# A change to a kernel

A Trainium2 kernel in raw Bass. Each change is traced through the code before it is run; then its result is given, and at the end why.

## The inputs

From the reference program:

~~~python
kernel_name = 'mk_sandwich_d1_jaxref_r8_49f40a'
~~~

The reference program's inputs, by name, type and shape:

~~~text
L0_attn_x: float32 [8, 512, 128]
L0_attn_w_qkv: float32 [128, 6144]
L0_attn_w_out: float32 [1024, 128]
L0_ffn_router_W: float32 [128, 15]
L0_ffn_router_b: float32 [15]
L0_ffn_sW1: float32 [128, 128]
L0_ffn_sb1: float32 [128]
L0_ffn_sW2: float32 [128, 128]
L0_ffn_sb2: float32 [128]
L0_ffn_eW1: float32 [15, 128, 128]
L0_ffn_eb1: float32 [15, 128]
L0_ffn_eW2: float32 [15, 128, 128]
L0_ffn_eb2: float32 [15, 128]
~~~

## The kernel

This version passes the check below. Parts that the changes do not touch are left out, as marked.

~~~python
import concourse.bass as bass
from concourse import mybir
from contextlib import ExitStack
P = 128
B, S, D = 8, 512, 128
H = 8
NT = S // P
E = 15
EA = E + 1
TOPK = 3
SCALE = float(D) ** -0.5
EPS = 1e-5
MASKED = -1e30
BIG = 3e38
F32 = mybir.dt.float32
F32R = mybir.dt.float32r
NORM_HEAD = 5
FFN_HEAD = 4
ROWS = [3, 2, 1, 0]
QKVS = dict(qu=0, ku=1, vu=2, q=3, k=4, v=5)
def castle_moe(nc, x, w_qkv, w_out, router_w, router_b, s_w1, s_b1, s_w2, s_b2, e_w1, e_b1, e_w2, e_b2, out):
    ALU, ACT, AX = mybir.AluOpType, mybir.ActivationFunctionType, mybir.AxisListType
    ctx = ExitStack()
    with ctx:
        def sb(name, shape, dt=F32):
            return ctx.enter_context(nc.sbuf_tensor(name, shape, dt))
        def sem(name):
            return ctx.enter_context(nc.semaphore(name))
        values = sb("values", [P, 2, NT, H * D])
        vu, vp = values[:, 0], values[:, 1]
# ... lines 31 to 50 left out
        ident, quarter = sb("ident", [P, P]), sb("quarter", [P, NT, P])
# ... lines 52 to 54 left out
        xn = sb("xn", [P, NT, D])
        xn_t, xn_hi, xn_lo = sb("xn_t", [P, S]), sb("xn_hi", [P, S], F32R), sb("xn_lo", [P, S], F32R)
# ... lines 57 to 62 left out
        normed, x1, x1n = sb("normed", [P, NT, D]), sb("x1", [P, NT, D]), sb("x1n", [P, NT, D])
# ... lines 64 to 68 left out
        cw, cw_t = sb("cw", [P, NT, EA]), sb("cw_t", [EA, S])
        hidden = [sb(f"hidden{n}", [P, S]) for n in range(2)]
        ffn, result = sb("ffn", [P, NT, D]), sb("result", [P, NT, D])
        bank = [ctx.enter_context(nc.psum_tensor(f"bank{n}", [P, 512], F32)) for n in range(8)]
        b_att, b_q, b_u, b_la = bank[0], bank[1], bank[2], bank[3]
        b_rows, b_pt = bank[4:6], bank[6:8]
        names = """w_loaded x_loaded ffn_loaded res_loaded consts_made stored
            wt_made wt_moved_a wt_moved_v prod_made prod_hi prod_lo wu_hi_made w1_hi_made splits_made b1_made b1_moved
            xn_ready xt_made xt_moved xhi_made xlo_made x1_ready val_made val_moved_a val_moved_v
            q_made u_made qhi_made qlo_made u_moved quku_made tanh_la la_made su_made tanh_made silu_made silu_masked
            row_made row_maxed row_exped inv_made row_normed pt_made pt_moved att_made att_moved atok_made
            stats_made mv_made var_ready rstd_ready x1n_ready normed_made yt_made yt_moved yhi_made ylo_made
            logits_made logits_shifted gates_exped route_step ties_ready ties_masked cw_ready cwt_made cwt_moved bias_made ffn_init
# ... lines 82 to 90 left out
        def _(sp):
            sp.dma_start(x_in[:, :, :], xv[0]).then_inc(s["x_loaded"], 16)
            for n in range(6):
                sp.dma_start(w_raw[:, n * 1024:(n + 1) * 1024], w_qkv[:, n * 1024:(n + 1) * 1024]).then_inc(s["w_loaded"], 16)
# ... lines 95 to 99 left out
            sp.dma_start(b1_raw[0:E, :], e_b1).then_inc(s["ffn_loaded"], 16)
            sp.dma_start(b1_raw[E:EA, :], s_b1.rearrange("(a n) -> a n", a=1)).then_inc(s["ffn_loaded"], 16)
            sp.dma_start(b2[0:E, :], e_b2).then_inc(s["ffn_loaded"], 16)
            sp.dma_start(b2[E:EA, :], s_b2.rearrange("(a n) -> a n", a=1)).then_inc(s["ffn_loaded"], 16)
            sp.dma_start(rw[:, :], router_w).then_inc(s["ffn_loaded"], 16)
            sp.dma_start(rb[:, :], router_b.partition_broadcast(P)).then_inc(s["stored"], 16)
            def batch(b, after, b_res):
                if after is not None:
                    sp.wait_ge(s["xn_ready"], b + 1)
                    sp.dma_start(x_in[:, :, :], xv[after]).then_inc(s["x_loaded"], 16)
                if b_res is not None:
                    sp.wait_ge(s["x1_ready"], b_res)
                sp.dma_start(x_res[:, :, :], xv[b]).then_inc(s["res_loaded"], 16)
                sp.wait_ge(s["result_ready"], b + 1)
                sp.dma_start(ov[b], result[:, :, :]).then_inc(s["stored"], 16)
# ... lines 115 to 120 left out
        def _(pool):
# ... lines 122 to 135 left out
            g.affine_select(out=lower[:, :, :], in_=lower[:, :, :], compare_op=ALU.is_gt, fill=0.0, base=0,
                            pattern=[[1, E], [-1, E]], channel_multiplier=0).then_inc(s["consts_made"], 1)
            def inv_sqrt(n):
                pool.wait_ge(s["var_ready"], n)
                g.tensor_tensor(rstd[:, :], var_eps[:, :], half_power[:, :], ALU.pow).then_inc(s["rstd_ready"], 1)
            def mask_silu(h):
                pool.reg_add(silu_count, silu_count, 1)
                pool.wait_ge(s["consts_made"], 8)
                pool.wait_ge(s["silu_made"], silu_count)
                g.affine_select(out=diag[h % 2], in_=diag[h % 2], compare_op=ALU.is_ge, fill=MASKED, base=0,
                                pattern=[[0, NT], [-1, P]], channel_multiplier=1).then_inc(s["silu_masked"], 1)
            def head(b, h, masks=True):
                for n, i in enumerate(ROWS):
                    pool.reg_add(row_count, row_count, 1)
                    pool.wait_ge(s["consts_made"], 8)
                    pool.wait_ge(s["inv_made"], row_count)
                    w = (i + 1) * P
                    g.tensor_scalar(probs[:, i, 0:w], probs[:, i, 0:w], row_inv[:, i:i + 1], 1.0,
                                    ALU.mult, ALU.mult).then_inc(s["row_normed"], 1)
                if masks:
                    mask_silu(h + 1)
            def mask_ties(b):
                pool.wait_ge(s["ties_ready"], b + 1)
                pairs = [P, NT, E, E]
                g.tensor_tensor(tied[:, :, :, :], ties[:, :, :].unsqueeze(2).to_broadcast(pairs),
                                lower[:, :, :].unsqueeze(1).to_broadcast(pairs), ALU.mult).then_inc(s["ties_masked"], 1)
            inv_sqrt(1)
            mask_silu(0)
            for h in range(FFN_HEAD + 1):
                head(0, h)
            with pool.Fori(0, B - 1) as b:
                for h in range(FFN_HEAD + 1, H):
                    head(b, h, masks=h < H - 1)
                    if h == NORM_HEAD:
                        inv_sqrt(4 * b + 2)
                mask_silu(0)
                inv_sqrt(4 * b + 3)
                for h in range(FFN_HEAD + 1):
                    head(b + 1, h)
                    if h == 0:
                        inv_sqrt(4 * b + 4)
                    if h == 2:
                        mask_ties(b)
                inv_sqrt(4 * b + 5)
            for h in range(FFN_HEAD + 1, H):
                head(B - 1, h, masks=h < H - 1)
            inv_sqrt(4 * B - 2)
            inv_sqrt(4 * B - 1)
            mask_ties(B - 1)
            inv_sqrt(4 * B)
        @block.tensor
        def _(pe):
            mm = nc.tensor.matmul
            def mm3(dst, a_hi, a_lo, c_hi, c_lo, start=True, stop=True):
                mm(dst, a_lo, c_hi, start=start, stop=False)
                mm(dst, a_hi, c_lo, start=False, stop=False)
                return mm(dst, a_hi, c_hi, start=False, stop=stop)
            def tile(t):
                return slice(t * P, (t + 1) * P)
            def transpose_x():
                for t in range(NT):
                    last = nc.tensor.transpose(b_q[:, tile(t)], xn[:, t, :], ident[:, :])
                last.then_inc(s["xt_made"], 1)
            def value_group(k, b):
                if k >= 2:
                    if k >= 10:
                        pe.wait_ge(s["val_moved_a"], 12 * b + k - 5)
                    elif k % 2 == 0:
                        pe.wait_ge(s["val_moved_a"], 12 * b + k // 2)
                    else:
                        pe.wait_ge(s["val_moved_v"], 4 * b + k // 2)
                hi, lo = ((wu_hi, wu_lo), (wv_hi, wv_lo))[k // 8]
                t, half = (k % 8) // 2, k % 2
                c = slice(half * 512, half * 512 + 512)
                mm3(b_rows[k % 2][:, :], xn_hi[:, tile(t)], xn_lo[:, tile(t)], hi[:, c], lo[:, c]).then_inc(s["val_made"], 1)
            def project_u(h):
                c = slice(h * D, (h + 1) * D)
                mm3(b_u[:, :], mu_hi[:, c], mu_lo[:, c], xn_hi[:, :], xn_lo[:, :]).then_inc(s["u_made"], 1)
            def project_q(h):
                c = slice(h * D, (h + 1) * D)
                mm3(b_q[:, :], mq_hi[:, c], mq_lo[:, c], xn_hi[:, :], xn_lo[:, :]).then_inc(s["q_made"], 1)
            def lookahead_logits(g1):
                pe.wait_ge(s["u_moved"], g1)
                if not isinstance(g1, int) or g1 > 1:
                    pe.wait_ge(s["silu_made"], g1 - 1)
                for t in range(NT):
                    last = mm(b_la[:, tile(t)], xn_t[:, tile(t)], qu_t[:, tile(t)], start=True, stop=True)
                last.then_inc(s["quku_made"], 1)
            def lookahead_sum(h, g1):
                pe.wait_ge(s["la_made"], g1)
                for t in range(NT):
                    last = mm(b_la[:, tile(t)], la_t[:, t, :], vu[:, t, h * D:(h + 1) * D], start=True, stop=True)
                last.then_inc(s["su_made"], 1)
            def score_row(n):
                i = ROWS[n]
                w = (i + 1) * P
                mm3(b_rows[n % 2][:, 0:w], q_hi[:, tile(i)], q_lo[:, tile(i)], xn_hi[:, 0:w], xn_lo[:, 0:w])\
                    .then_inc(s["row_made"], 1)
            def transpose_rows(rows, dst, signal=True):
                at = 0
                for i in rows:
                    for j in range(i + 1):
                        last = nc.tensor.transpose(dst[:, at:at + P], probs[:, i, tile(j)], ident[:, :])
                        at += P
                last.then_inc(s["pt_made"], 1)
            def attend(h, j):
                return mm(b_att[:, j * P:S], vp[:, j, h * D:(h + 1) * D], probs_t[h % 2][:, j, j * P:S],
                          start=(h == 0 and j == 0), stop=(h == H - 1 and j == NT - 1), skip_group_check=True)
            def hidden_layer(e):
                mm3(b_rows[e % 2][:, :], w1_hi[:, e, :], w1_lo[:, e, :], y_hi[:, :], y_lo[:, :]).then_inc(s["hid_made"], 1)
# ... lines 246 to 255 left out
            for k in range(10):
# ... lines 257 to 259 left out
                if k >= 4:
                    pe.wait_ge(s["wt_moved_a" if k % 2 == 0 else "wt_moved_v"], (k - 4) // 2 + 1)
                for n in range(4):
                    h = half * 4 + n
# ... lines 264 to 276 left out
                    k += 1
            pe.wait_ge(s["ffn_loaded"], 16 * 9)
            nc.tensor.transpose(bank[6][:, 0:EA], b1_raw[:, :], ident[0:EA, 0:EA]).then_inc(s["b1_made"], 1)
            def head(b, h, finishing=None):
                g0 = H * b + h
                pe.wait_ge(s["qlo_made"], g0 + 1)
                score_row(0)
                score_row(1)
                if h < H - 1:
                    lookahead_logits(g0 + 2)
                if h:
                    pe.wait_ge(s["pt_moved"], 3 * g0)
                    attend(h - 1, 0)
                if finishing is not None and h == 2:
                    router_logits(finishing)
                pe.wait_ge(s["row_maxed"], 4 * g0 + 1)
                score_row(2)
                pe.wait_ge(s["row_maxed"], 4 * g0 + 2)
                score_row(3)
                if h == H - 1 and not isinstance(b, int):
                    pe.wait_ge(s["xn_ready"], b + 2)
                    transpose_x()
                if h:
                    attend(h - 1, 1)
                if h < H - 1:
                    lookahead_sum(h + 1, g0 + 2)
                    project_q(h + 1)
                if finishing is not None and h == 2:
                    pe.wait_ge(s["logits_shifted"], finishing + 1)
                pe.wait_ge(s["row_normed"], 4 * g0 + 1)
                transpose_rows([3], b_pt[0])
                pe.wait_ge(s["row_normed"], 4 * g0 + 4)
                transpose_rows([2, 0], b_pt[1])
                if finishing is not None and h == 1:
                    transpose_x1n(finishing, b_u)
                late_u = finishing is not None and h == 1
                if h < H - 2 and not late_u:
                    project_u(h + 2)
                if h:
                    attend(h - 1, 2)
                    attend(h - 1, 3)
                pe.wait_ge(s["pt_moved"], 3 * g0 + 1)
                transpose_rows([1], b_pt[0])
                if late_u:
                    pe.wait_ge(s["ylo_made"], finishing + 1)
                    project_u(h + 2)
            def transpose_x1n(b, dst):
                pe.wait_ge(s["x1n_ready"], b + 1)
                for t in range(NT):
                    last = nc.tensor.transpose(dst[:, tile(t)], x1n[:, t, :], ident[:, :])
                last.then_inc(s["yt_made"], 1)
            def router_logits(b):
                pe.wait_ge(s["ylo_made"], b + 1)
                for t in range(NT):
                    c = slice(t * 16, t * 16 + E)
                    last = mm(b_u[:, c], y_t[:, tile(t)], rw[:, :], start=True, stop=True)
                last.then_inc(s["logits_made"], 1)
            def experts(b, projected=None):
                hidden_layer(0)
                hidden_layer(1)
                pe.wait_ge(s["cw_ready"], b + 1)
                if projected is not None:
                    pe.wait_ge(s["u_moved"], projected)
                for t in range(NT):
                    last = nc.tensor.transpose(b_u[0:EA, tile(t)], cw[:, t, :], ident[:, :])
                last.then_inc(s["cwt_made"], 1)
                pe.wait_ge(s["cwt_moved"], b + 1)
                for t in range(NT):
                    last = mm(b_pt[1][:, tile(t)], cw_t[:, tile(t)], b2[:, :], start=True, stop=True)
                last.then_inc(s["bias_made"], 1)
                for e in range(EA):
                    output_layer(b, e)
                    if e + 2 < EA:
                        hidden_layer(e + 2)
            def attend_last(b):
                pe.wait_ge(s["pt_moved"], 3 * (H * b + H))
                for j in range(NT):
                    last = attend(H - 1, j)
                last.then_inc(s["att_made"], 1)
            def attention_tokens(b):
                pe.wait_ge(s["att_moved"], b + 1)
                for t in range(NT):
                    last = nc.tensor.transpose(b_pt[0][:, tile(t)], att_t[:, tile(t)], ident[:, :])
                last.then_inc(s["atok_made"], 1)
            pe.wait_ge(s["xn_ready"], 1)
            pe.wait_ge(s["prod_lo"], 6)
            transpose_x()
# ... lines 364 to 366 left out
                value_group(k, 0)
            project_u(0)
            project_q(0)
            lookahead_logits(1)
            for k in range(8, 12):
                value_group(k, 0)
            lookahead_sum(0, 1)
            project_u(1)
            for k in range(12, 16):
                value_group(k, 0)
            pe.wait_ge(s["val_moved_a"], 12)
            for h in range(FFN_HEAD + 1):
                head(0, h)
            with pe.Fori(0, B - 1) as b:
                for h in range(FFN_HEAD + 1, H):
                    head(b, h)
                pe.wait_ge(s["xlo_made"], b + 2)
                for k in range(4):
                    value_group(k, b + 1)
                attend_last(b)
                project_u(0)
                value_group(4, b + 1)
                project_q(0)
                value_group(5, b + 1)
                lookahead_logits(H * b + H + 1)
                value_group(6, b + 1)
                value_group(7, b + 1)
                attention_tokens(b)
                value_group(8, b + 1)
                lookahead_sum(0, H * b + H + 1)
                project_u(1)
                for k in range(9, 16):
                    value_group(k, b + 1)
                pe.wait_ge(s["val_moved_a"], 12 * b + 24)
                for h in range(FFN_HEAD):
                    head(b + 1, h, finishing=b)
                experts(b, H * (b + 1) + FFN_HEAD + 2)
                head(b + 1, FFN_HEAD)
            for h in range(FFN_HEAD + 1, H):
                head(B - 1, h)
            attend_last(B - 1)
            attention_tokens(B - 1)
            transpose_x1n(B - 1, b_u)
            router_logits(B - 1)
            experts(B - 1)
        @block.scalar
        def _(act):
            a = nc.scalar.activation
            def move_x(n):
                act.wait_ge(s["xt_made"], n)
                a(xn_t[:, :], b_q[:, :], ACT.Copy).then_inc(s["xt_moved"], 1)
                a(xn_hi[:, :], b_q[:, :], ACT.Copy).then_inc(s["xhi_made"], 1)
            def move_values(k, made):
                act.wait_ge(s["val_made"], made)
                t, half = (k % 8) // 2, k % 2
                a((vu, vp)[k // 8][:, t, half * 512:half * 512 + 512], b_rows[half][:, :], ACT.Copy).then_inc(s["val_moved_a"], 1)
            def move_u(g1):
                act.wait_ge(s["u_made"], g1)
                a(qu_t[:, :], b_u[:, :], ACT.Copy).then_inc(s["u_moved"], 1)
            def q_high(g1):
                act.wait_ge(s["q_made"], g1)
                a(q_hi[:, :], b_q[:, :], ACT.Copy).then_inc(s["qhi_made"], 1)
            def tanh_logits(g1):
                act.wait_ge(s["quku_made"], g1)
                a(b_la[:, :], b_la[:, :], ACT.Tanh, scale=0.5).then_inc(s["tanh_la"], 1)
            def tanh_sums(g1):
                act.wait_ge(s["su_made"], g1)
                a(tanh_su[:, :, :], b_la[:, :].rearrange("p (t q) -> p t q", t=NT), ACT.Tanh, scale=-1.0)\
                    .then_inc(s["tanh_made"], 1)
            for k in range(0, 10, 2):
                act.wait_ge(s["wt_made"], k + 1)
                a(w_t[:, k // 2, 0:512], bank[k % 4][:, :], ACT.Copy).then_inc(s["wt_moved_a"], 1)
            for k in range(6):
                act.wait_ge(s["prod_made"], k + 1)
                hi = prod_dst[products[k // 2][0]][0]
                a(hi[:, (k % 2) * 512:(k % 2) * 512 + 512], bank[k][:, :], ACT.Copy,
                  scale=1.0 if k >= 4 else SCALE).then_inc(s["prod_hi"], 1)
            act.wait_ge(s["w_loaded"], 16 * 7)
            a(wu_hi[:, :], w_raw[:, 2048:3072], ACT.Copy).then_inc(s["wu_hi_made"], 1)
            act.wait_ge(s["ffn_loaded"], 16 * 9)
            a(w1_hi[:, :, :], w1_raw, ACT.Copy).then_inc(s["w1_hi_made"], 1)
            act.wait_ge(s["b1_made"], 1)
            a(b1[:, :], bank[6][:, 0:EA], ACT.Copy).then_inc(s["b1_moved"], 1)
            move_x(1)
            act.wait_ge(s["splits_made"], 3)
            def head(b, h, finishing=None):
                g0 = H * b + h
                for n, i in enumerate(ROWS):
                    act.wait_ge(s["row_maxed"], 4 * g0 + n + 1)
                    w = (i + 1) * P
                    a(probs[:, i, 0:w], probs[:, i, 0:w], ACT.Exp, bias=neg_max[:, i:i + 1], scale=-1.0,
                      accum_out=row_sum[:, i:i + 1]).then_inc(s["row_exped"], 1)
                    if n == 0 and h < H - 1:
                        tanh_logits(g0 + 2)
                if h < H - 1:
                    tanh_sums(g0 + 2)
                    q_high(g0 + 2)
                elif not isinstance(b, int):
                    move_x(b + 2)
                if finishing is not None and h == 2:
                    exp_gates(finishing)
                late_u = finishing is not None and h == 1
                for n, rows in enumerate(([3], [2, 0], [1])):
                    if n == 2 and late_u:
                        move_x1n(finishing, b_u)
                    elif n == 2 and h < H - 2:
                        move_u(g0 + 3)
                    act.wait_ge(s["pt_made"], 3 * g0 + n + 1)
                    at = 0
                    for i in rows:
                        last = a(probs_t[h % 2][:, 0:i + 1, i * P:(i + 1) * P],
                                 b_pt[n % 2][:, at:at + (i + 1) * P].rearrange("p (j q) -> p j q", q=P), ACT.Copy)
                        at += (i + 1) * P
                    last.then_inc(s["pt_moved"], 1)
                if late_u:
                    move_u(g0 + 3)
            def move_x1n(b, src):
                act.wait_ge(s["yt_made"], b + 1)
                a(y_t[:, :], src[:, :], ACT.Copy).then_inc(s["yt_moved"], 1)
                a(y_hi[:, :], src[:, :], ACT.Copy).then_inc(s["yhi_made"], 1)
            def exp_gates(b):
                act.wait_ge(s["logits_shifted"], b + 1)
                a(gates[:, :, :], logits[:, :, :], ACT.Exp).then_inc(s["gates_exped"], 1)
            def relu(b, e):
                act.wait_ge(s["hid_made"], EA * b + e + 1)
                a(hidden[e % 2][:, :], b_rows[e % 2][:, :], ACT.Relu, bias=b1[:, e:e + 1]).then_inc(s["hid_ready"], 1)
            def experts(b):
                relu(b, 0)
                relu(b, 1)
                act.wait_ge(s["cwt_made"], b + 1)
                a(cw_t[:, :], b_u[0:EA, :], ACT.Copy).then_inc(s["cwt_moved"], 1)
                for e in range(2, EA):
                    relu(b, e)
            for k in range(0, 8, 2):
                move_values(k, k + 1)
            move_u(1)
            q_high(1)
            tanh_logits(1)
            for k in range(8, 12):
                move_values(k, k + 1)
            tanh_sums(1)
            move_u(2)
            for k in range(12, 16):
                move_values(k, k + 1)
            for h in range(FFN_HEAD + 1):
                head(0, h)
            with act.Fori(0, B - 1) as b:
                for h in range(FFN_HEAD + 1, H):
                    head(b, h)
                v0 = 16 * b + 17
                move_values(0, v0)
                move_values(2, v0 + 2)
                move_u(H * b + H + 1)
                move_values(4, v0 + 4)
# ... lines 521 to 525 left out
                move_u(H * b + H + 2)
                for k in range(9, 16):
                    move_values(k, v0 + k)
                for h in range(FFN_HEAD):
                    head(b + 1, h, finishing=b)
                experts(b)
                head(b + 1, FFN_HEAD)
            for h in range(FFN_HEAD + 1, H):
                head(B - 1, h)
            move_x1n(B - 1, b_u)
            exp_gates(B - 1)
            experts(B - 1)
        @block.vector
        def _(dve):
# ... lines 540 to 543 left out
            dve.reg_mov(row_count, 0)
            def norm_stats(tiles):
                for t in range(NT):
                    last = v.bn_stats(stats[:, t, :], tiles[t])
                last.then_inc(s["stats_made"], 1)
                dve.reg_add(norm_count, norm_count, 1)
                dve.wait_ge(s["consts_made"], 8)
                dve.wait_ge(s["stats_made"], norm_count)
                for t in range(NT):
                    last = v.bn_aggr(mv[:, t, :], stats[:, t, :])
                last.then_inc(s["mv_made"], 1)
                dve.wait_ge(s["mv_made"], norm_count)
                v.tensor_scalar(var_eps[:, :], mv[:, :, 1], EPS, None, ALU.add).then_inc(s["var_ready"], 1)
            def normalise(n, dst, tiles):
                dve.wait_ge(s["rstd_ready"], n)
                for t in range(NT):
                    last = v.tensor_scalar(dst[:, t, :], tiles[t], mv[:, t, 0:1], rstd[:, t:t + 1],
                                           ALU.subtract, ALU.mult)
                return last
            def low_part(dst, src, hi):
                return v.tensor_tensor(dst, src, hi.bitcast(F32), ALU.subtract)
            def x_low(n):
                dve.wait_ge(s["xhi_made"], n)
                low_part(xn_lo[:, :], b_q[:, :], xn_hi[:, :]).then_inc(s["xlo_made"], 1)
            def move_values(k, made):
                dve.wait_ge(s["val_made"], made)
                t = (k % 8) // 2
                v.tensor_copy((vu, vp)[k // 8][:, t, 512:1024], b_rows[1][:, :]).then_inc(s["val_moved_v"], 1)
            def q_low(g1):
                dve.wait_ge(s["qhi_made"], g1)
                low_part(q_lo[:, :], b_q[:, :], q_hi[:, :]).then_inc(s["qlo_made"], 1)
            def lookahead(g1):
                dve.wait_ge(s["tanh_la"], g1)
                v.scalar_tensor_tensor(la_t[:, :, :], b_la[:, :].rearrange("p (t q) -> p t q", t=NT), 1.0,
                                       quarter[:, :, :], ALU.add, ALU.mult).then_inc(s["la_made"], 1)
            def silu(g1, h):
                dve.wait_ge(s["tanh_made"], g1)
                v.scalar_tensor_tensor(diag[h % 2], tanh_su[:, :, :], 1.0, b_la[:, :].rearrange("p (t q) -> p t q", t=NT),
                                       ALU.subtract, ALU.mult).then_inc(s["silu_made"], 1)
            dve.wait_ge(s["x_loaded"], 16)
            dve.wait_ge(s["consts_made"], 8)
            x_tiles = [x_in[:, t, :] for t in range(NT)]
            norm_stats(x_tiles)
            normalise(1, xn, x_tiles).then_inc(s["xn_ready"], 1)
            for k in range(1, 10, 2):
                dve.wait_ge(s["wt_made"], k + 1)
                v.tensor_copy(w_t[:, k // 2, 512:1024], bank[k % 4][:, :]).then_inc(s["wt_moved_v"], 1)
            for k in range(6):
                dve.wait_ge(s["prod_hi"], k + 1)
# ... lines 593 to 602 left out
            def max_row(n, h):
                i = ROWS[n]
                w = (i + 1) * P
                dve.reg_add(row_count, row_count, 1)
                dve.wait_ge(s["consts_made"], 8)
                dve.wait_ge(s["row_made"], row_count)
                v.tensor_tensor_reduce(out=probs[:, i, 0:w], in0=b_rows[n % 2][:, 0:w], in1=neg_silu[h % 2][:, i, 0:w],
                                       scale=-1.0, scalar=BIG, op0=ALU.add, op1=ALU.min,
                                       accum_out=neg_max[:, i:i + 1]).then_inc(s["row_maxed"], 1)
            def invert_sum(n, g0):
                i = ROWS[n]
                dve.wait_ge(s["row_exped"], 4 * g0 + n + 1)
                v.reciprocal(row_inv[:, i:i + 1], row_sum[:, i:i + 1]).then_inc(s["inv_made"], 1)
            def head(b, h, finishing=None, finished=None):
                g0 = H * b + h
                dve.wait_ge(s["silu_masked"], g0 + 1)
                max_row(0, h)
                max_row(1, h)
                invert_sum(0, g0)
                if h < H - 1:
                    lookahead(g0 + 2)
                invert_sum(1, g0)
                max_row(2, h)
                max_row(3, h)
                invert_sum(2, g0)
                invert_sum(3, g0)
                if h == NORM_HEAD and not isinstance(b, int):
                    dve.wait_ge(s["x_loaded"], 16 * b + 32)
                    norm_stats(x_tiles)
                if h == NORM_HEAD + 1 and not isinstance(b, int):
                    normalise(4 * b + 2, xn, x_tiles).then_inc(s["xn_ready"], 1)
                if finishing is not None and h == 0:
                    dve.wait_ge(s["x1_ready"], finishing + 1)
                    norm_stats(x1_tiles)
                if finishing is not None and h == 1:
                    normalise(4 * finishing + 4, x1n, x1_tiles).then_inc(s["x1n_ready"], 1)
                if finishing is not None and h == 2:
                    shift_logits(finishing)
                if finished is not None:
                    norm_stats(ffn_tiles)
                if h < H - 1:
                    silu(g0 + 2, h + 1)
                    q_low(g0 + 2)
                    if finishing is not None and h == 1:
                        x1n_low(finishing, b_u)
                elif not isinstance(b, int):
                    x_low(b + 2)
                if finishing is not None and h == 2:
                    route_softmax(finishing)
                    compare_gates()
                if finishing is not None and h == 3:
                    choose_experts(finishing)
                if finished is not None:
                    finish(finished, 4 * finished + 5)
            def x1n_low(b, src):
                dve.wait_ge(s["yhi_made"], b + 1)
                low_part(y_lo[:, :], src[:, :], y_hi[:, :]).then_inc(s["ylo_made"], 1)
            wide, pairs = [P, NT, E], [P, NT, E, E]
            dve.reg_mov(step_count, 0)
            def step(ins):
                ins.then_inc(s["route_step"], 1)
                dve.reg_add(step_count, step_count, 1)
                dve.wait_ge(s["consts_made"], 8)
                dve.wait_ge(s["route_step"], step_count)
            def shift_logits(b):
                dve.wait_ge(s["stored"], 16)
                dve.wait_ge(s["logits_made"], b + 1)
                raw = b_u[:, 0:NT * 16].rearrange("p (t e) -> p t e", t=NT)[:, :, 0:E]
                step(v.tensor_tensor(logits[:, :, :], raw, rb[:, :].unsqueeze(1).to_broadcast(wide), ALU.add))
                step(v.tensor_reduce(top[:, :], logits[:, :, :], AX.X, ALU.max))
                v.tensor_tensor(logits[:, :, :], logits[:, :, :], top[:, :].unsqueeze(2).to_broadcast(wide), ALU.subtract)\
                    .then_inc(s["logits_shifted"], 1)
            def route_softmax(b):
                dve.wait_ge(s["gates_exped"], b + 1)
                step(v.tensor_reduce(route_sum[:, :], gates[:, :, :], AX.X, ALU.add))
                step(v.reciprocal(route_inv[:, :], route_sum[:, :]))
                step(v.tensor_tensor(gates[:, :, :], gates[:, :, :], route_inv[:, :].unsqueeze(2).to_broadcast(wide), ALU.mult))
            def compare_gates():
                for t in range(NT):
                    last = v.max(top8[:, t, :], gates[:, t, :])
                step(last)
                kth = top8[:, :, TOPK - 1:TOPK].to_broadcast(wide)
                v.tensor_tensor(above[:, :, :], gates[:, :, :], kth, ALU.is_gt)
                step(v.tensor_tensor(ties[:, :, :], gates[:, :, :], kth, ALU.is_equal))
                v.tensor_reduce(n_above[:, :], above[:, :, :], AX.X, ALU.add).then_inc(s["ties_ready"], 1)
            def choose_experts(b):
                dve.wait_ge(s["ties_masked"], b + 1)
                step(v.tensor_reduce(rank[:, :, :], tied[:, :, :, :], AX.X, ALU.add))
                step(v.tensor_tensor(rank[:, :, :], rank[:, :, :], n_above[:, :].unsqueeze(2).to_broadcast(wide), ALU.add))
                step(v.scalar_tensor_tensor(ties[:, :, :], rank[:, :, :], float(TOPK), ties[:, :, :], ALU.is_lt, ALU.mult))
                step(v.tensor_tensor(ties[:, :, :], ties[:, :, :], above[:, :, :], ALU.add))
                v.tensor_tensor(cw[:, :, 0:E], ties[:, :, :], gates[:, :, :], ALU.mult).then_inc(s["cw_ready"], 1)
            def experts(b):
                dve.wait_ge(s["bias_made"], b + 1)
                v.tensor_copy(ffn[:, :, :], b_pt[1][:, :].rearrange("p (t n) -> p t n", t=NT)).then_inc(s["ffn_init"], 1)
                dve.wait_ge(s["ffn_init"], b + 1)
                for e in range(EA):
                    dve.wait_ge(s["ye_made"], EA * b + e + 1)
                    if e:
                        dve.wait_ge(s["ye_added"], EA * b + e)
                    for t in range(NT):
                        last = v.scalar_tensor_tensor(ffn[:, t, :], b_pt[e % 2][:, t * P:(t + 1) * P], cw[:, t, e:e + 1],
                                                      ffn[:, t, :], ALU.mult, ALU.add)
                    last.then_inc(s["ye_added"], 1)
                dve.wait_ge(s["ye_added"], EA * b + EA)
            def finish(b, n):
                normalise(n, normed, ffn_tiles).then_inc(s["normed_made"], 1)
                dve.wait_ge(s["normed_made"], 2 * b + 2)
                dve.wait_ge(s["stored"], 16 * b + 16)
                v.tensor_tensor(result[:, :, :], normed[:, :, :], x1[:, :, :], ALU.add).then_inc(s["result_ready"], 1)
            def move_attention(b):
                dve.wait_ge(s["att_made"], b + 1)
                v.tensor_copy(att_t[:, :], b_att[:, :]).then_inc(s["att_moved"], 1)
            def add_attention(b, n):
                normalise(n, normed, att_tiles).then_inc(s["normed_made"], 1)
                dve.wait_ge(s["res_loaded"], 16 * b + 16)
                dve.wait_ge(s["normed_made"], 2 * b + 1)
                v.tensor_tensor(x1[:, :, :], normed[:, :, :], x_res[:, :, :], ALU.add).then_inc(s["x1_ready"], 1)
            att_tiles = [b_pt[0][:, t * P:(t + 1) * P] for t in range(NT)]
            x1_tiles = [x1[:, t, :] for t in range(NT)]
            ffn_tiles = [ffn[:, t, :] for t in range(NT)]
            for k in range(1, 8, 2):
                move_values(k, k + 1)
            q_low(1)
            lookahead(1)
            silu(1, 0)
            for h in range(FFN_HEAD + 1):
                head(0, h)
            with dve.Fori(0, B - 1) as b:
                for h in range(FFN_HEAD + 1, H):
                    head(b, h)
                v0 = 16 * b + 17
                move_values(1, v0 + 1)
                move_values(3, v0 + 3)
                move_attention(b)
                move_values(5, v0 + 5)
                q_low(H * b + H + 1)
                lookahead(H * b + H + 1)
                move_values(7, v0 + 7)
                silu(H * b + H + 1, 0)
                dve.wait_ge(s["atok_made"], b + 1)
                norm_stats(att_tiles)
                add_attention(b, 4 * b + 3)
                for h in range(FFN_HEAD):
                    head(b + 1, h, finishing=b)
                experts(b)
                head(b + 1, FFN_HEAD, finished=b)
            for h in range(FFN_HEAD + 1, H):
                head(B - 1, h)
            last_b = B - 1
            move_attention(last_b)
            dve.wait_ge(s["atok_made"], last_b + 1)
            norm_stats(att_tiles)
            add_attention(last_b, 4 * last_b + 2)
            dve.wait_ge(s["x1_ready"], last_b + 1)
            norm_stats(x1_tiles)
            normalise(4 * last_b + 3, x1n, x1_tiles).then_inc(s["x1n_ready"], 1)
            x1n_low(last_b, b_u)
            shift_logits(last_b)
# ... lines 762 to 767 left out
_INS = ["x", "w_qkv", "w_out", "router_W", "router_b", "sW1", "sb1", "sW2", "sb2", "eW1", "eb1", "eW2", "eb2"]
def kernel(**inputs):
# ... lines 770 to 774 left out
    for n in _INS:
        a = np.ascontiguousarray(inputs[("L0_attn_" if n in _INS[:3] else "L0_ffn_") + n])
        arrays[f"in_{n}"] = a
        args.append(nc.dram_tensor(f"in_{n}", a.shape, F32, kind="ExternalInput").ap())
    args.append(nc.dram_tensor("out", (B, S, D), F32, kind="ExternalOutput").ap())
# ... lines 780 to 782 left out
~~~

## The check

Each version is built for the chip and then run in the instruction-level simulator with its race detector on. The run must end, and the outputs must be finite and agree with the reference within bounds. A version can fail by a data race, a semaphore race, a deadlock, NaN or inf, wrong values, a read of memory that it has not written, or a refusal by the build. The simulator fills memory that was never written with NaN and refuses most reads of bytes that still belong to an earlier tile.

## Change 1, to the kernel above

~~~diff
--- before.py
+++ after.py
@@ -14,8 +14,8 @@
 BIG = 3e38
 F32 = mybir.dt.float32
 F32R = mybir.dt.float32r
-NORM_HEAD = 5
 FFN_HEAD = 4
+LOOP_HEAD = 6
 ROWS = [3, 2, 1, 0]
 QKVS = dict(qu=0, ku=1, vu=2, q=3, k=4, v=5)
 def castle_moe(nc, x, w_qkv, w_out, router_w, router_b, s_w1, s_b1, s_w2, s_b2, e_w1, e_b1, e_w2, e_b2, out):
@@ -72,6 +72,10 @@
         bank = [ctx.enter_context(nc.psum_tensor(f"bank{n}", [P, 512], F32)) for n in range(8)]
         b_att, b_q, b_u, b_la = bank[0], bank[1], bank[2], bank[3]
         b_rows, b_pt = bank[4:6], bank[6:8]
+        VALUES_V = [1, 3, 5, 7]
+        VALUES_A = [k for k in range(16) if k not in VALUES_V]
+        def value_bank(k):
+            return (bank[4], bank[5], bank[7])[(k + 2) % 3]
         names = """w_loaded x_loaded ffn_loaded res_loaded consts_made stored
             wt_made wt_moved_a wt_moved_v prod_made prod_hi prod_lo wu_hi_made w1_hi_made splits_made b1_made b1_moved
             xn_ready xt_made xt_moved xhi_made xlo_made x1_ready val_made val_moved_a val_moved_v
@@ -161,23 +165,24 @@
                                 lower[:, :, :].unsqueeze(1).to_broadcast(pairs), ALU.mult).then_inc(s["ties_masked"], 1)
             inv_sqrt(1)
             mask_silu(0)
-            for h in range(FFN_HEAD + 1):
+            for h in range(LOOP_HEAD):
                 head(0, h)
             with pool.Fori(0, B - 1) as b:
-                for h in range(FFN_HEAD + 1, H):
+                for h in range(LOOP_HEAD, H):
                     head(b, h, masks=h < H - 1)
-                    if h == NORM_HEAD:
+                    if h == H - 2:
                         inv_sqrt(4 * b + 2)
+                inv_sqrt(4 * b + 3)
                 mask_silu(0)
-                inv_sqrt(4 * b + 3)
-                for h in range(FFN_HEAD + 1):
+                for h in range(LOOP_HEAD):
                     head(b + 1, h)
                     if h == 0:
                         inv_sqrt(4 * b + 4)
                     if h == 2:
                         mask_ties(b)
-                inv_sqrt(4 * b + 5)
-            for h in range(FFN_HEAD + 1, H):
+                    if h == FFN_HEAD:
+                        inv_sqrt(4 * b + 5)
+            for h in range(LOOP_HEAD, H):
                 head(B - 1, h, masks=h < H - 1)
             inv_sqrt(4 * B - 2)
             inv_sqrt(4 * B - 1)
@@ -197,17 +202,18 @@
                     last = nc.tensor.transpose(b_q[:, tile(t)], xn[:, t, :], ident[:, :])
                 last.then_inc(s["xt_made"], 1)
             def value_group(k, b):
-                if k >= 2:
-                    if k >= 10:
-                        pe.wait_ge(s["val_moved_a"], 12 * b + k - 5)
-                    elif k % 2 == 0:
-                        pe.wait_ge(s["val_moved_a"], 12 * b + k // 2)
-                    else:
-                        pe.wait_ge(s["val_moved_v"], 4 * b + k // 2)
+                if k >= 3:
+                    wait_values(k - 3, b)
                 hi, lo = ((wu_hi, wu_lo), (wv_hi, wv_lo))[k // 8]
                 t, half = (k % 8) // 2, k % 2
                 c = slice(half * 512, half * 512 + 512)
-                mm3(b_rows[k % 2][:, :], xn_hi[:, tile(t)], xn_lo[:, tile(t)], hi[:, c], lo[:, c]).then_inc(s["val_made"], 1)
+                mm3(value_bank(k)[:, :], xn_hi[:, tile(t)], xn_lo[:, tile(t)], hi[:, c], lo[:, c])\
+                    .then_inc(s["val_made"], 1)
+            def wait_values(k, b):
+                if k in VALUES_V:
+                    pe.wait_ge(s["val_moved_v"], 4 * b + VALUES_V.index(k) + 1)
+                else:
+                    pe.wait_ge(s["val_moved_a"], 12 * b + VALUES_A.index(k) + 1)
             def project_u(h):
                 c = slice(h * D, (h + 1) * D)
                 mm3(b_u[:, :], mu_hi[:, c], mu_lo[:, c], xn_hi[:, :], xn_lo[:, :]).then_inc(s["u_made"], 1)
@@ -280,7 +286,11 @@
             def head(b, h, finishing=None):
                 g0 = H * b + h
                 pe.wait_ge(s["qlo_made"], g0 + 1)
+                if h == 0:
+                    wait_values(13, b)
                 score_row(0)
+                if h == 0:
+                    wait_values(14, b)
                 score_row(1)
                 if h < H - 1:
                     lookahead_logits(g0 + 2)
@@ -298,6 +308,8 @@
                     transpose_x()
                 if h:
                     attend(h - 1, 1)
+                if finishing is not None and h == 1:
+                    transpose_x1n(finishing, b_u)
                 if h < H - 1:
                     lookahead_sum(h + 1, g0 + 2)
                     project_q(h + 1)
@@ -306,20 +318,19 @@
                 pe.wait_ge(s["row_normed"], 4 * g0 + 1)
                 transpose_rows([3], b_pt[0])
                 pe.wait_ge(s["row_normed"], 4 * g0 + 4)
+                if h == 0:
+                    wait_values(15, b)
                 transpose_rows([2, 0], b_pt[1])
-                if finishing is not None and h == 1:
-                    transpose_x1n(finishing, b_u)
-                late_u = finishing is not None and h == 1
-                if h < H - 2 and not late_u:
+                if h < H - 2 and not (finishing is not None and h == 1):
                     project_u(h + 2)
                 if h:
                     attend(h - 1, 2)
                     attend(h - 1, 3)
+                if finishing is not None and h == 1:
+                    pe.wait_ge(s["ylo_made"], finishing + 1)
+                    project_u(h + 2)
                 pe.wait_ge(s["pt_moved"], 3 * g0 + 1)
                 transpose_rows([1], b_pt[0])
-                if late_u:
-                    pe.wait_ge(s["ylo_made"], finishing + 1)
-                    project_u(h + 2)
             def transpose_x1n(b, dst):
                 pe.wait_ge(s["x1n_ready"], b + 1)
                 for t in range(NT):
@@ -331,15 +342,13 @@
                     c = slice(t * 16, t * 16 + E)
                     last = mm(b_u[:, c], y_t[:, tile(t)], rw[:, :], start=True, stop=True)
                 last.then_inc(s["logits_made"], 1)
-            def experts(b, projected=None):
+            def experts(b):
+                pe.wait_ge(s["cw_ready"], b + 1)
+                for t in range(NT):
+                    last = nc.tensor.transpose(b_q[0:EA, tile(t)], cw[:, t, :], ident[:, :])
+                last.then_inc(s["cwt_made"], 1)
                 hidden_layer(0)
                 hidden_layer(1)
-                pe.wait_ge(s["cw_ready"], b + 1)
-                if projected is not None:
-                    pe.wait_ge(s["u_moved"], projected)
-                for t in range(NT):
-                    last = nc.tensor.transpose(b_u[0:EA, tile(t)], cw[:, t, :], ident[:, :])
-                last.then_inc(s["cwt_made"], 1)
                 pe.wait_ge(s["cwt_moved"], b + 1)
                 for t in range(NT):
                     last = mm(b_pt[1][:, tile(t)], cw_t[:, tile(t)], b2[:, :], start=True, stop=True)
@@ -370,17 +379,18 @@
             lookahead_logits(1)
             for k in range(8, 12):
                 value_group(k, 0)
+            wait_values(7, 0)
             lookahead_sum(0, 1)
             project_u(1)
             for k in range(12, 16):
                 value_group(k, 0)
-            pe.wait_ge(s["val_moved_a"], 12)
-            for h in range(FFN_HEAD + 1):
+            for h in range(LOOP_HEAD):
                 head(0, h)
             with pe.Fori(0, B - 1) as b:
-                for h in range(FFN_HEAD + 1, H):
+                for h in range(LOOP_HEAD, H):
                     head(b, h)
                 pe.wait_ge(s["xlo_made"], b + 2)
+                pe.wait_ge(s["pt_moved"], 3 * (H * b + H) - 1)
                 for k in range(4):
                     value_group(k, b + 1)
                 attend_last(b)
@@ -393,16 +403,19 @@
                 value_group(7, b + 1)
                 attention_tokens(b)
                 value_group(8, b + 1)
+                wait_values(6, b + 1)
+                wait_values(7, b + 1)
                 lookahead_sum(0, H * b + H + 1)
                 project_u(1)
                 for k in range(9, 16):
                     value_group(k, b + 1)
-                pe.wait_ge(s["val_moved_a"], 12 * b + 24)
                 for h in range(FFN_HEAD):
                     head(b + 1, h, finishing=b)
-                experts(b, H * (b + 1) + FFN_HEAD + 2)
-                head(b + 1, FFN_HEAD)
-            for h in range(FFN_HEAD + 1, H):
+                pe.wait_ge(s["qlo_made"], H * (b + 1) + FFN_HEAD + 1)
+                experts(b)
+                for h in range(FFN_HEAD, LOOP_HEAD):
+                    head(b + 1, h)
+            for h in range(LOOP_HEAD, H):
                 head(B - 1, h)
             attend_last(B - 1)
             attention_tokens(B - 1)
@@ -419,7 +432,7 @@
             def move_values(k, made):
                 act.wait_ge(s["val_made"], made)
                 t, half = (k % 8) // 2, k % 2
-                a((vu, vp)[k // 8][:, t, half * 512:half * 512 + 512], b_rows[half][:, :], ACT.Copy).then_inc(s["val_moved_a"], 1)
+                a((vu, vp)[k // 8][:, t, half * 512:half * 512 + 512], value_bank(k)[:, :], ACT.Copy).then_inc(s["val_moved_a"], 1)
             def move_u(g1):
                 act.wait_ge(s["u_made"], g1)
                 a(qu_t[:, :], b_u[:, :], ACT.Copy).then_inc(s["u_moved"], 1)
@@ -458,6 +471,8 @@
                       accum_out=row_sum[:, i:i + 1]).then_inc(s["row_exped"], 1)
                     if n == 0 and h < H - 1:
                         tanh_logits(g0 + 2)
+                if finishing is not None and h == 1:
+                    move_x1n(finishing, b_u)
                 if h < H - 1:
                     tanh_sums(g0 + 2)
                     q_high(g0 + 2)
@@ -465,11 +480,8 @@
                     move_x(b + 2)
                 if finishing is not None and h == 2:
                     exp_gates(finishing)
-                late_u = finishing is not None and h == 1
                 for n, rows in enumerate(([3], [2, 0], [1])):
-                    if n == 2 and late_u:
-                        move_x1n(finishing, b_u)
-                    elif n == 2 and h < H - 2:
+                    if n == 2 and h < H - 2:
                         move_u(g0 + 3)
                     act.wait_ge(s["pt_made"], 3 * g0 + n + 1)
                     at = 0
@@ -478,8 +490,6 @@
                                  b_pt[n % 2][:, at:at + (i + 1) * P].rearrange("p (j q) -> p j q", q=P), ACT.Copy)
                         at += (i + 1) * P
                     last.then_inc(s["pt_moved"], 1)
-                if late_u:
-                    move_u(g0 + 3)
             def move_x1n(b, src):
                 act.wait_ge(s["yt_made"], b + 1)
                 a(y_t[:, :], src[:, :], ACT.Copy).then_inc(s["yt_moved"], 1)
@@ -491,11 +501,9 @@
                 act.wait_ge(s["hid_made"], EA * b + e + 1)
                 a(hidden[e % 2][:, :], b_rows[e % 2][:, :], ACT.Relu, bias=b1[:, e:e + 1]).then_inc(s["hid_ready"], 1)
             def experts(b):
-                relu(b, 0)
-                relu(b, 1)
                 act.wait_ge(s["cwt_made"], b + 1)
-                a(cw_t[:, :], b_u[0:EA, :], ACT.Copy).then_inc(s["cwt_moved"], 1)
-                for e in range(2, EA):
+                a(cw_t[:, :], b_q[0:EA, :], ACT.Copy).then_inc(s["cwt_moved"], 1)
+                for e in range(EA):
                     relu(b, e)
             for k in range(0, 8, 2):
                 move_values(k, k + 1)
@@ -508,10 +516,10 @@
             move_u(2)
             for k in range(12, 16):
                 move_values(k, k + 1)
-            for h in range(FFN_HEAD + 1):
+            for h in range(LOOP_HEAD):
                 head(0, h)
             with act.Fori(0, B - 1) as b:
-                for h in range(FFN_HEAD + 1, H):
+                for h in range(LOOP_HEAD, H):
                     head(b, h)
                 v0 = 16 * b + 17
                 move_values(0, v0)
@@ -529,8 +537,9 @@
                 for h in range(FFN_HEAD):
                     head(b + 1, h, finishing=b)
                 experts(b)
-                head(b + 1, FFN_HEAD)
-            for h in range(FFN_HEAD + 1, H):
+                for h in range(FFN_HEAD, LOOP_HEAD):
+                    head(b + 1, h)
+            for h in range(LOOP_HEAD, H):
                 head(B - 1, h)
             move_x1n(B - 1, b_u)
             exp_gates(B - 1)
@@ -568,7 +577,7 @@
             def move_values(k, made):
                 dve.wait_ge(s["val_made"], made)
                 t = (k % 8) // 2
-                v.tensor_copy((vu, vp)[k // 8][:, t, 512:1024], b_rows[1][:, :]).then_inc(s["val_moved_v"], 1)
+                v.tensor_copy((vu, vp)[k // 8][:, t, 512:1024], value_bank(k)[:, :]).then_inc(s["val_moved_v"], 1)
             def q_low(g1):
                 dve.wait_ge(s["qhi_made"], g1)
                 low_part(q_lo[:, :], b_q[:, :], q_hi[:, :]).then_inc(s["qlo_made"], 1)
@@ -621,39 +630,39 @@
                 invert_sum(0, g0)
                 if h < H - 1:
                     lookahead(g0 + 2)
+                elif not isinstance(b, int):
+                    normalise(4 * b + 2, xn, x_tiles).then_inc(s["xn_ready"], 1)
+                if finishing is not None and h == 1:
+                    normalise(4 * finishing + 4, x1n, x1_tiles).then_inc(s["x1n_ready"], 1)
                 invert_sum(1, g0)
                 max_row(2, h)
                 max_row(3, h)
                 invert_sum(2, g0)
                 invert_sum(3, g0)
-                if h == NORM_HEAD and not isinstance(b, int):
-                    dve.wait_ge(s["x_loaded"], 16 * b + 32)
-                    norm_stats(x_tiles)
-                if h == NORM_HEAD + 1 and not isinstance(b, int):
-                    normalise(4 * b + 2, xn, x_tiles).then_inc(s["xn_ready"], 1)
+                if finishing is not None and h == 1:
+                    x1n_low(finishing, b_u)
+                if finishing is not None and h == 2:
+                    shift_logits(finishing)
+                if finishing is not None and h == 3:
+                    choose_experts(finishing)
+                if h < H - 1:
+                    silu(g0 + 2, h + 1)
+                    q_low(g0 + 2)
+                elif not isinstance(b, int):
+                    x_low(b + 2)
                 if finishing is not None and h == 0:
                     dve.wait_ge(s["x1_ready"], finishing + 1)
                     norm_stats(x1_tiles)
-                if finishing is not None and h == 1:
-                    normalise(4 * finishing + 4, x1n, x1_tiles).then_inc(s["x1n_ready"], 1)
-                if finishing is not None and h == 2:
-                    shift_logits(finishing)
-                if finished is not None:
-                    norm_stats(ffn_tiles)
-                if h < H - 1:
-                    silu(g0 + 2, h + 1)
-                    q_low(g0 + 2)
-                    if finishing is not None and h == 1:
-                        x1n_low(finishing, b_u)
-                elif not isinstance(b, int):
-                    x_low(b + 2)
                 if finishing is not None and h == 2:
                     route_softmax(finishing)
                     compare_gates()
-                if finishing is not None and h == 3:
-                    choose_experts(finishing)
-                if finished is not None:
+                if finished is not None and h == FFN_HEAD:
+                    norm_stats(ffn_tiles)
+                if finished is not None and h == FFN_HEAD + 1:
                     finish(finished, 4 * finished + 5)
+                if h == H - 2 and not isinstance(b, int):
+                    dve.wait_ge(s["x_loaded"], 16 * b + 32)
+                    norm_stats(x_tiles)
             def x1n_low(b, src):
                 dve.wait_ge(s["yhi_made"], b + 1)
                 low_part(y_lo[:, :], src[:, :], y_hi[:, :]).then_inc(s["ylo_made"], 1)
@@ -726,10 +735,10 @@
             q_low(1)
             lookahead(1)
             silu(1, 0)
-            for h in range(FFN_HEAD + 1):
+            for h in range(LOOP_HEAD):
                 head(0, h)
             with dve.Fori(0, B - 1) as b:
-                for h in range(FFN_HEAD + 1, H):
+                for h in range(LOOP_HEAD, H):
                     head(b, h)
                 v0 = 16 * b + 17
                 move_values(1, v0 + 1)
@@ -739,15 +748,16 @@
                 q_low(H * b + H + 1)
                 lookahead(H * b + H + 1)
                 move_values(7, v0 + 7)
-                silu(H * b + H + 1, 0)
                 dve.wait_ge(s["atok_made"], b + 1)
                 norm_stats(att_tiles)
+                silu(H * b + H + 1, 0)
                 add_attention(b, 4 * b + 3)
                 for h in range(FFN_HEAD):
                     head(b + 1, h, finishing=b)
                 experts(b)
-                head(b + 1, FFN_HEAD, finished=b)
-            for h in range(FFN_HEAD + 1, H):
+                for h in range(FFN_HEAD, LOOP_HEAD):
+                    head(b + 1, h, finished=b)
+            for h in range(LOOP_HEAD, H):
                 head(B - 1, h)
             last_b = B - 1
             move_attention(last_b)
~~~

### Trace

1. Hunks in diff order.
- Constants: `NORM_HEAD` goes and `LOOP_HEAD = 6` arrives.
- `value_bank`: value groups rotate over banks 7, 4, 5; `VALUES_V`/`VALUES_A` give indices.
- Pool: loop split at 6; `inv_sqrt(4b+2)` after head 6, `4b+3` before `mask_silu(0)`, `4b+5` after head 4.
- PE: `wait_values`; waits for 13, 14, 15 in head 0; x1n transposes and late `project_u` earlier in head 1; `cw` transposes go to `b_q`; extra waits on `pt_moved`, `qlo_made`, values 6 and 7.
- ACT: value banks, earlier `move_x1n`, `move_u` uniform, `cw_t` from `b_q` before the relus.
- DVE: value bank, norm placement, att stats before `silu`, `finish` in head 5.

2. Value banks. `(k+2) % 3` gives k=0→7, 1→4, 2→5, 3→7, and 13→4, 14→5, 15→7. `VALUES_A` is 0,2,4,6,8..15, twelve entries. Thus `wait_values(13, 0)` is `val_moved_a >= 10`, 14 is 11, 15 is 12; V counts reach 4 per batch. Each group k waits for mover k-3, the preceding user of its bank. ACT and DVE both address `value_bank(k)`, so the moved bank matches the written one.

3. First use of bank 7 in the prologue. The printed weight moves use banks 0–3, products 0–5, `b1` bank 6. Banks 4 and 5 held products; `prod_lo >= 6` precedes the groups. Lines 364–366 are left out, but nothing printed puts earlier data in bank 7.

4. Does group 0 in the loop overwrite transposes still being copied from bank 7? Head 7 has g0 = 8b+7, and its second move gives `pt_moved` = 3(8b+7)+2 = 24b+23. The new wait is `3 * (H * b + H) - 1` = 24b+23, exact. For groups 1 and 2, banks 4 and 5 were read by `max_row(2)` and `max_row(3)`; PE has passed `row_normed >= 4*g0+4`, which follows `row_maxed`. Closed.

5. The blanket wait `val_moved_a, 12*b+24` is removed. In head 0, `score_row(0)` writes bank 4 after value 13, `score_row(1)` bank 5 after 14, and `transpose_rows([2, 0], b_pt[1])` bank 7 after 15. `vp` is first read by `attend(0, 0)` in head 1, after the wait for 15. `vu` is read by `lookahead_sum(0, ...)`: in the loop 6 and 7 are awaited; in the prologue group 9 already waits for 6 and group 10 for 7. No early read.

6. Can the value chain lock up? Prologue PE groups 8–11 need movers 5, 6, 7, 8: DVE moves 1, 3, 5, 7 first, and ACT moves 8 after `tanh_logits(1)`, which PE has enabled. Group 12 needs 9, which ACT moves before `tanh_sums(1)`. In the loop, group 8 needs V move 5, after `move_attention`, itself after `attend_last`. ACT lines 521–525 are left out and unchanged; the visible waits make no cycle.

7. Norm order and counts. For b=0, `norm_stats(x_tiles)` at the end of head 6 is number 2, attention 3, x1 after head 0 is 4, ffn after head 4 is 5. Trip b=1 starts at 6 = 4·1+2. At b=6 the last is 29, then the epilogue uses 30, 31, 32, as Pool's `4*B-2`, `4*B-1`, `4*B`. Each stats call is followed by its own `normalise` before `mv` is rewritten.

8. Does a Pool wait block the DVE that feeds it? Head 6 on DVE does `silu` for head 7 before `norm_stats`; Pool masks it, then does `inv_sqrt(4b+2)`, and DVE's head 7 normalise waits on that alone. At the seam DVE does attention stats, `silu`, then `add_attention`; Pool does `inv_sqrt(4b+3)`, then `mask_silu(0)`: same order. Head 0 and head 4 both have `silu` before stats, matching Pool's `head` before `inv_sqrt`. No cycle.

9. `x_in` and stores. `finish` at head 5 raises `result_ready`; the SP loop then passes to the next batch and, with `xn_ready` b+2 from head 7 of the previous trip, reloads `x_in`. DVE waits for `x_loaded` at the end of head 6, after `finish`. Had it come before, there would be a cycle; it does not. `finish` reads `x1` before the next `add_attention` writes it.

10. Head 7 x path. `xn_ready` now comes before `invert_sum(1)`. PE waits for it after `score_row(3)`, whose `row_maxed >= 4*g0+2` comes from `max_row(1)`, before normalise. `transpose_x` writes `b_q`, whose last reader `q_low` was awaited by `qlo_made >= g0+1`. ACT's `move_x` follows all four exps, so the score matmuls reading `xn_hi` are done.

11. Head 1, `b_u`: is head 2's u still there when x1n is transposed? `lookahead_logits(g0+2)` waits for `u_moved` of g0+2, just that u, earlier in the same head. ACT reads `b_u` twice, DVE after `yhi_made`, and PE waits `ylo_made` before `project_u(3)`. DVE reaches `x1n_low` after `invert_sum(3)`, whose own wait is on ACT's exps; ACT's `move_x1n` follows those exps and needs `yt_made`. PE's transposes need `x1n_ready`, before `invert_sum(1)`. Then ACT's `tanh_sums` waits on PE's next sum. ACT's `move_u` precedes its third move, matching PE's `project_u` before `transpose_rows([1])`. Closed.

12. Head 2 and 3 routing. `router_logits` writes `b_u` after `u_moved` for head 3; PE waits `logits_shifted` before `project_u(4)`. `silu` and `q_low` precede `route_softmax`, and ACT's `exp_gates` follows `q_high`. `choose_experts` in head 3 precedes `silu`, needing `ties_masked`, which Pool gives after masking head 3. No loop.

13. `cw` in `b_q`. `qlo_made >= H*(b+1)+5` is head 4's q, projected in head 3, so both readers are done. ACT copies `b_q[0:EA]` first; PE waits `cwt_moved` before anything later, so `project_q(5)` is safe. Bias writes bank 7: `cwt_moved` follows head 3's probability moves on ACT, whose queue the Trainium skill calls strict FIFO. In the epilogue, head 7 awaited the last `q_low` and projects nothing more. `output_layer` is partly left out; its call order is unchanged.

14. Leftovers. Heads 4 and 5 follow `experts` on PE, ACT and DVE alike; Pool runs 0–5 in one range. Old `projected`, `late_u` and `NORM_HEAD` have no printed uses left. Operand shapes and engines are as before; there is no new allocation.

15. Weighing. No fault follows from the printed lines. The riskiest new access is value group 0 into bank 7 at the batch seam, closed by the `pt_moved` wait of 24b+23; next is `cw` into `b_q`, closed by the `qlo_made` wait. A pass is forecast, with residual doubt for left-out ACT lines.

Verdict before the run: it passes the check (chance of passing: 86 in 100).

### Result

The version passed the check.

## Why change 1 passed

A near version failed with a data race:

~~~text
RaceCondition: Single-core race (core 0)
READ(values) without proper synchronization with prior op WRITE(values) which is Activation instruction #133, but this READ is only synchronized with Activation instructions through #132.
Prior Instruction I-2392 : ACT Activation wait:S[val_made]>=R[Activation_tmp_2389] out=[dt.float32@values_set+3072:[[8192, 128], [1, 512]]] in=[dt.float32@bank7_set:[[512, 128], [1, 512]], 0, 1, 0] func=ActivationFunctionType.Copy  update:S[val_moved_a]++1
[cut]
~~~

From that version to this one (the hunks that bear on the fault; 9 others are left out):

~~~diff
--- before.py
+++ after.py
@@ -400,4 +404,6 @@
                 attention_tokens(b)
                 value_group(8, b + 1)
+                wait_values(6, b + 1)
+                wait_values(7, b + 1)
                 lookahead_sum(0, H * b + H + 1)
                 project_u(1)
~~~

The weakest place is the batch seam, where `lookahead_sum(0, H * b + H + 1)` follows `value_group(8, b + 1)`. With three banks, group 8 waits only for value 5, through `wait_values(k - 3, b)`. `lookahead_sum(0, ...)` reads `vu[:, t, 0:128]` for every t, so it needs values 0, 2, 4 and 6. Groups 3, 5 and 7 have waited for 0, 2 and 4; nothing printed orders 6 except `wait_values(6, b + 1)`, which asks for `val_moved_a >= 12 * (b + 1) + 4`.

The near version lacks that line. The ACT write it names has offset 3072 = 3 * 1024 elements, 512 columns, source bank 7: that is value 6 (t = 3, half 0, `value_bank(6)` = bank 7), and its register-held `val_made` wait fits the loop. The reader is cut from the message; it is likely the PE matmul of `lookahead_sum(0, ...)`. `la_made` does not help: it covers ACT work only up to the tanh, which likely is #132. The old two-bank kernel had the order for free, because its group 8, called with `b + 1`, waited for `val_moved_a >= 12 * (b + 1) + 4`. The neighbouring `wait_values(7, b + 1)` is spare for this read, since value 7 fills columns 512 to 1023.

The rule, that a reader must wait for the move that wrote its bytes, comes from the message.

The trace in hindsight. The forecast was right. Step 5 decided it: "in the loop 6 and 7 are awaited" names the line that the near version lacked. Only the wait for 6 guards head 0's read.

Step 13 has one false phrase: "PE waits `cwt_moved` before anything later". `hidden_layer(0)` and `hidden_layer(1)` stand between the `cw` transposes and that wait. They write `b_rows`, not `b_q`, and `project_q(5)` still comes after it, so the conclusion holds.

The other counts recompute: 24b+23, 10/11/12, 29 and 30 to 32. Steps 6 and 9 lean on left-out ACT and SP lines, step 3 on the left-out start of the value loop, step 13 on `output_layer`. The pass settles those doubts for the simulated run; the chip was not run.

To carry over. When a buffer rotation gets deeper, its slot-reuse waits reach further back, so look for readers of the moved data that those waits had covered by accident, and recount which move each one still needs.
